# A change to a kernel

A Trainium2 kernel in Tile for eight cores. Each change is traced through the code before it is run; then its result is given, and at the end why.

## The inputs

From the reference program:

~~~python
kernel_name = 'mk_prb_d2_jaxref_r4_7aa8d6'
~~~

The reference program's inputs, by name, type and shape, before any split over the cores:

~~~text
L0_attn_x: bfloat16 [2, 2048, 256]
L0_attn_w_qkv: bfloat16 [256, 768]
L0_attn_w_out: bfloat16 [256, 256]
L0_ffn_w1: bfloat16 [1024, 256]
L0_ffn_b1: bfloat16 [1024]
L0_ffn_w2: bfloat16 [256, 1024]
L0_ffn_b2: bfloat16 [256]
L1_attn_time_mix_k: bfloat16 [256]
L1_attn_time_mix_v: bfloat16 [256]
L1_attn_time_mix_r: bfloat16 [256]
L1_attn_W_k: bfloat16 [256, 256]
L1_attn_W_v: bfloat16 [256, 256]
L1_attn_W_r: bfloat16 [256, 256]
L1_attn_W_o: bfloat16 [256, 256]
L1_attn_time_decay: bfloat16 [256]
L1_attn_time_first: bfloat16 [256]
L1_ffn_router: bfloat16 [256, 8]
L1_ffn_experts_gate: bfloat16 [8, 256, 128]
L1_ffn_experts_up: bfloat16 [8, 256, 128]
L1_ffn_experts_down: bfloat16 [8, 128, 256]
L1_ffn_shared_gate: bfloat16 [256, 256]
L1_ffn_shared_up: bfloat16 [256, 256]
L1_ffn_shared_down: bfloat16 [256, 256]
~~~

## The kernel

This version passes the check below.

~~~python
import numpy as np
import ml_dtypes
import concourse.bass as bass
import concourse.tile as tile
from concourse import mybir
F32 = mybir.dt.float32
BF = mybir.dt.bfloat16
I32 = mybir.dt.int32
ALU = mybir.AluOpType
ACTF = mybir.ActivationFunctionType
P = 128
NCH = 4
CH = 512
BLK = 128
HB = BLK + 1
SL = 130
GROUPS = [list(range(8))]
NEG = -1.0e30
def input_shard_spec():
    return {"L0_attn_x": ("core_a", None, None)}
def _tables():
    T, D = 2048, 16
    inv = 1.0 / (10000.0 ** (np.arange(0, D, 2, dtype=np.float32) / np.float32(D)))
    fr = np.outer(np.arange(T, dtype=np.float32), inv.astype(np.float32)).astype(np.float32)
    cos, sin = np.cos(fr).T, np.sin(fr).T
    c16 = np.repeat(cos, 2, axis=0)
    s16 = np.repeat(sin, 2, axis=0).copy()
    s16[0::2] *= -1.0
    tq = np.tile(np.concatenate([c16, s16], 0), (4, 1))
    tc_ = np.tile(c16, (8, 1))
    ts_ = np.tile(s16, (8, 1))
    return [np.ascontiguousarray(a).astype(ml_dtypes.bfloat16) for a in (tq, tc_, ts_)]
def kernel(tc, ins, outs):
    nc = tc.nc
    out = outs[0]
    V, S, G, PE, SY = nc.vector, nc.scalar, nc.gpsimd, nc.tensor, nc.sync
    pid = nc.partition_id()
    grp = pid // 4
    j = pid % 4
    tq_d, tc_d, ts_d = [nc.inline_tensor(a, name=n) for a, n in zip(_tables(), ("ropeq", "ropec", "ropes"))]
    ident_np = np.eye(P, dtype=np.float32).astype(ml_dtypes.bfloat16)
    tri_np = np.triu(np.ones((P, P), np.float32)).astype(ml_dtypes.bfloat16)
    cst_d = nc.inline_tensor(np.concatenate([ident_np, tri_np, np.ones((P, P), ml_dtypes.bfloat16) * ml_dtypes.bfloat16(1.0 / 256)], 1), name="cst")
    hm_np = np.ones((8, P, 4), np.float32)
    hm_np[0, :, 0] = 0.0
    hm_np[4, :, 0] = 0.0
    hm_d = nc.inline_tensor(hm_np, name="hmask")
    x = ins["L0_attn_x"][0]
    from contextlib import ExitStack
    ctx = ExitStack()
    with ctx:
        cp = ctx.enter_context(tc.sbuf_pool(name="const", bufs=1))
        wk = ctx.enter_context(tc.sbuf_pool(name="work", bufs=2))
        pp = ctx.enter_context(tc.sbuf_pool(name="probs", bufs=5))
        ps_s = ctx.enter_context(tc.psum_pool(name="ps_s", bufs=2))
        ps_pv = ctx.enter_context(tc.psum_pool(name="ps_pv", bufs=1))
        ps_mm = ctx.enter_context(tc.psum_pool(name="ps_mm", bufs=3))
        def mm_tile():
            return ps_mm.tile([P, 512], F32, name="mm")
        def tr_tile():
            t = ps_mm.tile([P, 1024], BF, name="trp", tag="mm")
            return t
        ET = mybir.EngineType
        ctx.enter_context(tc.manual_schedule(engines={ET.PE, ET.Activation, ET.DVE, ET.Pool, ET.SP}))
        def after(inst, dep):
            tc.add_manual_dep(inst.ins if hasattr(inst, "ins") else inst, (dep.ins if hasattr(dep, "ins") else dep).name,
                              mybir.DependencyInfo(mybir.DependencyClass.Sync, mybir.DependencyReason.DATA), reason="order")
        xo = cp.tile([P, 4, 256], BF, name="xo")
        for c in range(4):
            (SY if c == 0 else G).dma_start(out=xo[:, c, :], in_=x[bass.ds(j * BLK + CH * c, BLK), :])
        cst = cp.tile([P, 3 * P], BF, name="cst")
        SY.dma_start(out=cst[:], in_=cst_d[:, :])
        ident, tri, onesm = cst[:, 0:P], cst[:, P:2 * P], cst[:, 2 * P:3 * P]
        wqkv = ins["L0_attn_w_qkv"]
        wraw = cp.tile([P, 2, 3, 64], BF, name="wraw")
        for s in range(3):
            S.dma_start(out=wraw[:, :, s, :], in_=wqkv.rearrange("(k p) c -> p k c", p=P)[:, :, bass.ds(j * 64 + 256 * s, 64)])
        tq = cp.tile([P, 2048], BF, name="tq")
        tcos = cp.tile([P, 2048], BF, name="tcos")
        tsin = cp.tile([P, 2048], BF, name="tsin")
        def rope_load(c):
            for d, t in ((tq_d, tq), (tc_d, tcos), (ts_d, tsin)):
                SY.dma_start(out=t[:, CH * c:CH * (c + 1)], in_=d[:, CH * c:CH * (c + 1)])
        rope_load(0)
        w1n = cp.tile([P, 8, 256], BF, name="w1n")
        def mid_loads(dep):
            after(SY.dma_start(out=w1n[:], in_=ins["L0_ffn_w1"].rearrange("(n p) d -> p n d", p=P)), dep)
            rope_load(1)
        w2n = cp.tile([P, 2, 1024], BF, name="w2n")
        xh = cp.tile([4, 256], BF, name="xh")
        hm = cp.tile([P, 4], F32, name="hm")
        vecb = cp.tile([P, 24], BF, name="vecb")
        vec = cp.tile([P, 24], F32, name="vec")
        wn = cp.tile([P, 4, 2, 256], BF, name="wn")
        wout = cp.tile([P, 4, 256], BF, name="wout")
        gate = cp.tile([P, 2, 8, P], BF, name="gate")
        up = cp.tile([P, 2, 8, P], BF, name="up")
        down = cp.tile([P, 8, 256], BF, name="down")
        sgu = cp.tile([P, 2, 2, 256], BF, name="sgu")
        sdown = cp.tile([P, 2, 256], BF, name="sdown")
        rout = cp.tile([P, 2, 8], BF, name="rout")
        rout32 = cp.tile([P, 2, 8], F32, name="rout32")
        b1, b2 = vec[:, 0:8], vec[:, 8:10]
        mixv = [vec[:, 10 + 2 * i:12 + 2 * i] for i in range(3)]
        wdec, ufirst = vec[:, 16:18], vec[:, 18:20]
        def late_loads(dep):
            after(SY.dma_start(out=w2n[:], in_=ins["L0_ffn_w2"].rearrange("(n p) d -> p n d", p=P)), dep)
            rope_load(2)
            for i, n in enumerate(("W_k", "W_v", "W_r", "W_o")):
                SY.dma_start(out=wn[:, i, :, :], in_=ins["L1_attn_" + n].rearrange("(n p) d -> p n d", p=P))
            SY.dma_start(out=vecb[:, 0:8], in_=ins["L0_ffn_b1"].rearrange("(n p) -> p n", p=P))
            for i, n in enumerate(("L0_ffn_b2", "L1_attn_time_mix_k", "L1_attn_time_mix_v", "L1_attn_time_mix_r",
                                   "L1_attn_time_decay", "L1_attn_time_first")):
                SY.dma_start(out=vecb[:, 8 + 2 * i:10 + 2 * i], in_=ins[n].rearrange("(n p) -> p n", p=P))
            for hh in range(4):
                SY.dma_start(out=wout[32 * hh:32 * hh + 16, :, :],
                             in_=ins["L0_attn_w_out"].rearrange("(g r) c -> r g c", r=64)[16 * hh:16 * hh + 16, :, :])
            rope_load(3)
            SY.dma_start(out=xh[0:1, :], in_=x[bass.ds((j * BLK + 2047) % 2048, 1), :])
            for c in range(1, 4):
                SY.dma_start(out=xh[c:c + 1, :], in_=x[bass.ds(j * BLK + (CH * c - 1), 1), :])
            SY.dma_start(out=hm[:], in_=hm_d[bass.ds(pid, 1), :, :].rearrange("a p f -> (a p) f"))
            SY.dma_start(out=rout[:], in_=ins["L1_ffn_router"].rearrange("(k p) e -> p k e", p=P))
            for t, n in ((gate, "experts_gate"), (up, "experts_up")):
                for k in range(2):
                    SY.dma_start(out=t[:, k, :, :], in_=ins["L1_ffn_" + n][:, k * P:(k + 1) * P, :].rearrange("e p d -> p e d"))
            SY.dma_start(out=down[:], in_=ins["L1_ffn_experts_down"].rearrange("e p d -> p e d"))
            for i, n in enumerate(("shared_gate", "shared_up")):
                SY.dma_start(out=sgu[:, i, :, :], in_=ins["L1_ffn_" + n].rearrange("(k p) d -> p k d", p=P))
            SY.dma_start(out=sdown[:], in_=ins["L1_ffn_shared_down"].rearrange("(k p) d -> p k d", p=P))
        def rsqrt(vin, shape, pool, nm):
            hv = pool.tile(shape, F32, name=nm + "hv")
            ti = pool.tile(shape, I32, name=nm + "ti")
            y = pool.tile(shape, F32, name=nm + "y")
            a = pool.tile(shape, F32, name=nm + "a")
            V.tensor_scalar(hv[:], vin, 1.0, 1e-5, op0=ALU.mult, op1=ALU.add)
            V.tensor_scalar(ti[:], hv[:].bitcast(I32), 1, None, op0=ALU.logical_shift_right)
            V.tensor_scalar(y[:].bitcast(I32), ti[:], -1.0, float(0x5F3759DF), op0=ALU.mult, op1=ALU.add)
            V.tensor_scalar(hv[:], hv[:], -0.5, None, op0=ALU.mult)
            for _ in range(2):
                V.tensor_tensor(a[:], y[:], y[:], op=ALU.mult)
                V.tensor_tensor(a[:], a[:], hv[:], op=ALU.mult)
                V.scalar_tensor_tensor(y[:], a[:], 1.5, y[:], op0=ALU.add, op1=ALU.mult)
            return y
        wqk = cp.tile([P, 2, 3, 4, 32], BF, name="wqk")
        def wqk_prep():
            for k in range(2):
                q4 = wraw[:, k, 0, :].rearrange("p (h d) -> p h d", d=16)
                k4 = wraw[:, k, 1, :].rearrange("p (h d) -> p h d", d=16)
                for dst, lo, src, sw in ((0, 0, q4, 0), (0, 16, q4, 1), (1, 0, k4, 0), (1, 16, k4, 0), (2, 0, k4, 1), (2, 16, k4, 1)):
                    o = wqk[:, k, dst, :, lo:lo + 16]
                    if sw:
                        G.tensor_copy(o[:, :, 0:16:2], src[:, :, 1:16:2])
                        V.tensor_copy(o[:, :, 1:16:2], src[:, :, 0:16:2])
                    else:
                        (V if lo == 0 else G).tensor_copy(o, src)
        qT = cp.tile([P, 2048], BF, name="qT")
        kT = cp.tile([P, 2048], BF, name="kT")
        vv = cp.tile([P, 16, 4, 32], BF, name="vv")
        xs = [cp.tile([P, 2, P], BF, name=f"xs{c}") for c in range(4)]
        xg = [cp.tile([P, 8, 2, P], BF, name=f"xg{c}") for c in range(4)]
        xlast = cp.tile([P, 40, 2], BF, name="xlast")
        eps = cp.tile([P, 1], F32, name="eps")
        V.memset(eps[:], 1e-5)
        def ownln(c0, c1):
            n_ = c1 - c0
            st = wk.tile([P, n_, 6], F32, name=f"st{c0}", bufs=1)
            mv = wk.tile([P, n_, 2], F32, name=f"mv{c0}", bufs=1)
            for n in range(n_):
                V.bn_stats(st[:, n, :], xo[:, c0 + n, :])
            for n in range(n_):
                V.bn_aggr(mv[:, n, :], st[:, n, :])
            rs = wk.tile([P, n_], F32, name=f"rs{c0}", bufs=1)
            S.activation(rs[:], mv[:, :, 1], ACTF.Sqrt, bias=eps[:])
            V.reciprocal(rs[:], rs[:])
            xn = wk.tile([P, n_, 256], BF, name=f"xn{c0}", bufs=1)
            for n in range(n_):
                V.tensor_scalar(xn[:, n, :], xo[:, c0 + n, :], mv[:, n, 0:1], rs[:, n:n + 1], op0=ALU.subtract, op1=ALU.mult)
            for n in range(n_):
                tp = tr_tile()
                for m in range(2):
                    PE.transpose(tp[:, m * P:(m + 1) * P], xn[:, n, m * P:(m + 1) * P], ident)
                last = S.copy(xs[c0 + n][:], tp[:, 0:256].rearrange("p (m t) -> p m t", m=2))
            return last
        def xgather(c):
            with tc.collective(replica_groups=GROUPS, shared_outs=[xg[c][:]], sems=1) as cc:
                (sem,) = cc.sems
                inc = cc.remote_dma_broadcast_einops(xg[c][:], xs[c][:], remote_sem=sem, repeat="R p k t -> S p R k t")
                cc.wait_inc(sem, inc, acquire=[xg[c][:]])
        def xlast_copy(c):
            return G.tensor_copy(xlast[:, 8 + 8 * c:16 + 8 * c, :], xg[c][:, :, :, P - 1])
        def prep(c):
            tcols = slice(CH * c, CH * (c + 1))
            def xr(k):
                return xg[c][:, bass.ds(grp * 4, 4), k, :]
            def proj(w):
                pt = mm_tile()
                for k in range(2):
                    PE.matmul(pt[:], lhsT=wqk[:, k, w, :, :].rearrange("p h d -> p (h d)"), rhs=xr(k), start=(k == 0), stop=(k == 1))
                return pt
            V.tensor_tensor(qT[:, tcols], proj(0)[:], tq[:, tcols], op=ALU.mult)
            yield 0
            ka = wk.tile([P, CH], BF, name="ka", bufs=1)
            V.tensor_tensor(ka[:], proj(1)[:], tcos[:, tcols], op=ALU.mult)
            yield 0
            kb = wk.tile([P, CH], BF, name="kb", bufs=1)
            V.tensor_tensor(kb[:], proj(2)[:], tsin[:, tcols], op=ALU.mult)
            V.tensor_tensor(kT[:, tcols], ka[:], kb[:], op=ALU.add)
            yield 0
            pv = mm_tile()
            for n in range(4):
                for k in range(2):
                    PE.matmul(pv[:, n * 64:(n + 1) * 64], lhsT=xg[c][:, bass.ds(grp * 4 + n, 1), k, :].rearrange("p a t -> p (a t)"), rhs=wraw[:, k, 2, :],
                              start=(k == 0), stop=(k == 1))
            V.tensor_copy(vv[:, 4 * c:4 * c + 4, :, 0:16], pv[:, 0:256].rearrange("p (n h d) -> p n h d", n=4, h=4))
            yield 0
        osend = [cp.tile([P, 8, SL], BF, name=f"osend{i}") for i in range(2)]
        ohalo = cp.tile([P, 1], BF, name="ohalo")
        V.memset(ohalo[:], 0.0)
        recvs = [cp.tile([P, 8, SL], BF, name=f"recv{i}") for i in range(4)]
        pvts = {}
        def qk(c, kb, hp):
            r = kb - 4 * c
            qs = 128 * r if r > 0 else 0
            n = 512 - qs
            sc = ps_s.tile([P, 2, 512], F32, name="sc")
            for h2 in range(2):
                h = 2 * hp + h2
                PE.matmul(sc[:, h2, 0:n], lhsT=kT[32 * h:32 * h + 32, kb * P:(kb + 1) * P],
                          rhs=qT[32 * h:32 * h + 32, CH * c + qs:CH * (c + 1)], start=True, stop=True)
            pr = pp.tile([P, 2, 512], BF, name="pr")
            S.activation(pr[:, :, 0:n], sc[:, :, 0:n], ACTF.Exp, scale=0.25)
            if r >= 0:
                G.affine_select(out=pr[:, :, 0:P], in_=pr[:, :, 0:P], pattern=[[0, 2], [1, P]], compare_op=ALU.is_ge,
                                fill=0.0, base=0, channel_multiplier=-1)
            return pr
        def pv_mm(c, kb, prs):
            r = kb - 4 * c
            qs = 128 * r if r > 0 else 0
            n = 512 - qs
            if kb == 0:
                pvts[c] = ps_pv.tile([P, 512], F32, name="pvt")
            pvt = pvts[c]
            for hp in range(2):
                for h2 in range(2):
                    h = 2 * hp + h2
                    PE.matmul(pvt[32 * h:32 * h + 32, qs:512], lhsT=vv[:, kb, h, :], rhs=prs[hp][:, h2, 0:n],
                              start=(kb == 0), stop=(kb == 4 * c + 3), skip_group_check=True)
        def norm(c):
            pvt = pvts[c]
            ot = wk.tile([P, 16, 32], F32, name="ot", bufs=1)
            V.transpose(ot[:].rearrange("p b r -> p (b r)"), pvt[:])
            rc = wk.tile([P, 16], F32, name="rc")
            V.reciprocal(rc[:], ot[:, :, 16])
            V.tensor_tensor(on[:, :, 0:16], ot[:, :, 0:16], rc[:].unsqueeze(2).to_broadcast([P, 16, 16]), op=ALU.mult)
            yield 0
            ob = wk.tile([P, 512], BF, name="ob", bufs=1)
            V.transpose(ob[:], on[:].rearrange("p b r -> p (b r)"))
            os_ = osend[c % 2]
            own = os_[:, bass.ds(grp * 4, 4), :]
            V.tensor_copy(own[:, :, 1:HB], ob[:].rearrange("p (s t) -> p s t", s=4))
            V.tensor_copy(own[:, 1:4, 0:1], ob[:].rearrange("p (s t) -> p s t", s=4)[:, 0:3, P - 1:P])
            V.tensor_copy(own[:, 0:1, 0:1], ohalo[:].unsqueeze(1))
            V.tensor_copy(ohalo[:], ob[:, 511:512])
            rv = recvs[c]
            with tc.collective(replica_groups=GROUPS, shared_outs=[rv[:]], sems=1) as cc:
                (sem,) = cc.sems
                inc = cc.remote_dma_broadcast_einops(rv[:], os_[:], remote_sem=sem, rearrange="R p S t -> S p R t")
                cc.wait_inc(sem, inc, acquire=[rv[:]])
            yield 0
        w1T = cp.tile([P, 2, 1024], BF, name="w1T")
        w2T = cp.tile([P, 8, 256], BF, name="w2T")
        al1 = cp.tile([P, 8], F32, name="al1")
        wAB = cp.tile([P, 3, 2, 2, 256], BF, name="wAB")
        woT = cp.tile([P, 2, 256], BF, name="woT")
        woc = cp.tile([P, 4, 256], BF, name="woc")
        fb = cp.tile([P, 2, 4, HB], F32, name="fb")
        fbc = cp.tile([P, 2, 4, HB], F32, name="fbc")
        wdec_rep = cp.tile([P, 2, P], F32, name="wdec_rep")
        w128 = cp.tile([P, 2, 4], F32, name="w128")
        wcum = cp.tile([P, 2, P], F32, name="wcum")
        uwc = cp.tile([P, 8], F32, name="uwc")
        on = cp.tile([P, 16, 32], BF, name="on")
        al2 = cp.tile([P, 2], F32, name="al2")
        om = cp.tile([P, 6], F32, name="om")
        fbb = cp.tile([P, 2, 4, HB], BF, name="fbb")
        def memsets():
            for t in osend:
                V.memset(t[:], 0.0)
            V.memset(vv[:, :, :, 16:32], 1.0)
            V.memset(on[:, :, 16:32], 0.0)
            V.memset(xlast[:, 0:8, :], 0.0)
            V.memset(wout[:], 0.0)
            V.memset(zz[:], 0.0)
        sg1, sg2 = w1n, w2n
        def w1sign():
            V.tensor_reduce(al1[:], w1n[:], axis=mybir.AxisListType.X, op=ALU.add, apply_absolute_value=True)
            S.activation(sg1[:], w1n[:], ACTF.Sign)
        def wprep():
            for n in range(8):
                V.tensor_scalar(sg1[:, n, :], sg1[:, n, :], al1[:, n:n + 1], 1.0 / 256, op0=ALU.mult, op1=ALU.mult)
            yield 0
            for m in range(2):
                tp = tr_tile()
                for n in range(8):
                    PE.transpose(tp[:, n * P:(n + 1) * P], sg1[:, n, m * P:(m + 1) * P], ident)
                V.tensor_copy(w1T[:, m, :], tp[:])
                yield 0
            V.tensor_reduce(al2[:], w2n[:], axis=mybir.AxisListType.X, op=ALU.add, apply_absolute_value=True)
            S.activation(sg2[:], w2n[:], ACTF.Sign)
            yield 0
            for n in range(2):
                V.tensor_scalar(sg2[:, n, :], sg2[:, n, :], al2[:, n:n + 1], 1.0 / 1024, op0=ALU.mult, op1=ALU.mult)
            for n in range(2):
                tp = tr_tile()
                for kk in range(8):
                    PE.transpose(tp[:, kk * P:(kk + 1) * P], sg2[:, n, kk * P:(kk + 1) * P], ident)
                V.tensor_copy(w2T[:, :, n * P:(n + 1) * P], tp[:].rearrange("p (k d) -> p k d", k=8))
                yield 0
        def wprep2():
            V.tensor_copy(vec[:, 0:20], vecb[:, 0:20])
            V.tensor_scalar(om[:], vec[:, 10:16], -1.0, 1.0, op0=ALU.mult, op1=ALU.add)
            for i in range(4):
                tp = tr_tile()
                for m in range(2):
                    for n in range(2):
                        PE.transpose(tp[:, m * 256 + n * P:m * 256 + (n + 1) * P], wn[:, i, n, m * P:(m + 1) * P], ident)
                for m in range(2):
                    src = tp[:, m * 256:(m + 1) * 256]
                    if i == 3:
                        V.tensor_scalar(woT[:, m, :], src, 0.5 / (1.0 + 1e-9), None, op0=ALU.mult)
                    else:
                        V.tensor_scalar(wAB[:, i, 0, m, :], src, mixv[i][:, m:m + 1], None, op0=ALU.mult)
                        V.tensor_scalar(wAB[:, i, 1, m, :], src, om[:, 2 * i + m:2 * i + m + 1], None, op0=ALU.mult)
                yield 0
            rsum = wk.tile([P, 4], F32, name="rsum", bufs=1)
            V.tensor_reduce(rsum[:], wout[:], axis=mybir.AxisListType.X, op=ALU.add)
            V.tensor_scalar(rsum[:], rsum[:], 1.0 / 256, None, op0=ALU.mult)
            for g in range(4):
                V.tensor_scalar(woc[:, g, :], wout[:, g, :], rsum[:, g:g + 1], None, op0=ALU.subtract)
            yield 0
            for m in range(2):
                V.tensor_scalar(wdec_rep[:, m, :], zz[:], wdec[:, m:m + 1], None, op0=ALU.add)
                V.tensor_tensor_scan(wcum[:, m, :], wdec_rep[:, m, :], zz[:], 0.0, op0=ALU.add, op1=ALU.add)
            V.tensor_scalar(w128[:], wdec_rep[:, :, 0:4], 128.0, None, op0=ALU.mult)
            uw = wk.tile([P, 2], F32, name="uw", bufs=1)
            V.tensor_tensor(uw[:], wdec, ufirst, op=ALU.add)
            V.tensor_scalar(uwc[:, 0:2], uw[:], 30.0, None, op0=ALU.add)
            V.tensor_scalar(uwc[:, 2:4], uw[:], -30.0, None, op0=ALU.add)
            V.tensor_scalar(uwc[:, 4:6], uw[:], -0.5, None, op0=ALU.mult)
            V.tensor_scalar(uwc[:, 6:8], wdec, -1.0, None, op0=ALU.mult)
            V.tensor_copy(rout32[:], rout[:])
            V.tensor_scalar(sdown[:], sdown[:], 0.5, None, op0=ALU.mult)
            yield 0
        def ffn_in():
            for c in range(4):
                G.tensor_copy(xno[:, :, c, 1:HB], xs[c][:])
                G.tensor_copy(xno[:, :, c, 0:1], xlast[:, bass.ds(grp * 4 + (j + 3) % 4 + (j + 3) // 4 * 8 + 8 * c, 1), :].rearrange("p a k -> p k a"))
            yield 0
            for m in range(2):
                tp = tr_tile()
                for c in range(4):
                    PE.transpose(tp[:, c * P:(c + 1) * P], xo[:, c, m * P:(m + 1) * P], ident)
                PE.transpose(tp[:, 512:516], xh[:, m * P:(m + 1) * P], ident[0:4, 0:4])
                V.tensor_copy(xoT[:, m, :, 1:HB], tp[:, 0:512].rearrange("p (c t) -> p c t", c=4))
                V.tensor_copy(xoT[:, m, :, 0:1], tp[:, 512:516].unsqueeze(2))
                yield 0
        xno = wk.tile([P, 2, 4, HB], BF, name="xno", bufs=1)
        xoT = wk.tile([P, 2, 4, HB], BF, name="xoT", bufs=1)
        hg = wk.tile([P, 8, 2, 2 * HB], BF, name="hg", bufs=1)
        def ffn_hidden():
            for m in range(8):
                ph = ps_s.tile([P, 2, 512], F32, name="sc")
                for half in range(2):
                    for k in range(2):
                        PE.matmul(ph[:, half, 0:2 * HB], lhsT=w1T[:, k, m * P:(m + 1) * P],
                                  rhs=xno[:, k, 2 * half:2 * half + 2, :].rearrange("p c t -> p (c t)"), start=(k == 0), stop=(k == 1))
                S.activation(hg[:, m, :, :], ph[:, :, 0:2 * HB], ACTF.Gelu, bias=b1[:, m:m + 1])
        def ffn_out():
            for half in range(2):
                for n in range(2):
                    pf = mm_tile()
                    for k in range(8):
                        PE.matmul(pf[:, 0:2 * HB], lhsT=w2T[:, k, n * P:(n + 1) * P], rhs=hg[:, k, half, :], start=(k == 0), stop=(k == 7))
                    V.scalar_tensor_tensor(fb[:, n, 2 * half:2 * half + 2, :].rearrange("p c t -> p (c t)"), pf[:, 0:2 * HB], b2[:, n:n + 1],
                                           xoT[:, n, 2 * half:2 * half + 2, :].rearrange("p c t -> p (c t)"), op0=ALU.add, op1=ALU.add)
                    V.tensor_copy(fbb[:, n, 2 * half:2 * half + 2, :].rearrange("p c t -> p (c t)"), fb[:, n, 2 * half:2 * half + 2, :].rearrange("p c t -> p (c t)"))
                    yield 0
                pm = mm_tile()
                for n in range(2):
                    PE.matmul(pm[:, 0:2 * HB], lhsT=onesm, rhs=fbb[:, n, 2 * half:2 * half + 2, :].rearrange("p c t -> p (c t)"), start=(n == 0), stop=(n == 1))
                for n in range(2):
                    V.tensor_tensor(fbc[:, n, 2 * half:2 * half + 2, :].rearrange("p c t -> p (c t)"),
                                    fb[:, n, 2 * half:2 * half + 2, :].rearrange("p c t -> p (c t)"), pm[:, 0:2 * HB], op=ALU.subtract)
                yield 0
        pcar = cp.tile([P, 2, 1], F32, name="pcar")
        qcar = cp.tile([P, 2, 1], F32, name="qcar")
        zz = cp.tile([P, P], F32, name="zz")
        V.memset(pcar[:], NEG)
        V.memset(qcar[:], 0.0)
        ql = cp.tile([P, 2, P + 1], F32, name="ql")
        qa = cp.tile([P, 2, P + 1], F32, name="qa")
        V.memset(ql[:, :, 0:1], 0.0)
        V.memset(qa[:, :, 0:1], 1.0)
        def exchange(src, shape, nm):
            dst = wk.tile([P, 8] + shape, F32, name=nm)
            with tc.collective(replica_groups=GROUPS, shared_outs=[dst[:]], sems=1) as cc:
                (sem,) = cc.sems
                inc = cc.remote_dma_broadcast_einops(dst[:], src[:], remote_sem=sem, repeat="R p f -> S p R f")
                cc.wait_inc(sem, inc, acquire=[dst[:]])
            return dst
        def piece(c):
            rv = recvs[c]
            tail = c == 3
            own = [rv[:, bass.ds(grp * 4 + r, 1), :].rearrange("p a t -> p (a t)") for r in range(4)]
            pa = mm_tile()
            for n in range(2):
                for r in range(4):
                    PE.matmul(pa[:, n * 256:n * 256 + HB], lhsT=woc[:, r, n * P:(n + 1) * P], rhs=own[r][:, 0:HB], start=(r == 0), stop=(r == 3))
            xc = wk.tile([P, 2, HB], F32, name="xc")
            V.tensor_tensor(xc[:], pa[:].rearrange("p (n t) -> p n t", n=2)[:, :, 0:HB], fbc[:, :, c, :], op=ALU.add)
            sq = wk.tile([P, 2, HB], BF, name="sq")
            V.tensor_tensor(sq[:], xc[:], xc[:], op=ALU.mult)
            yield 1.3
            pvr = mm_tile()
            for n in range(2):
                PE.matmul(pvr[:, 0:1], lhsT=sq[:, n, 1:HB], rhs=onesm[:, 0:1], start=(n == 0), stop=(n == 1))
            for n in range(2):
                PE.matmul(pvr[:, 1:2], lhsT=sq[:, n, 0:1].to_broadcast([P, P]), rhs=onesm[:, 0:1], start=(n == 0), stop=(n == 1))
            rs = rsqrt(pvr[:, 0:2], [P, 2], wk, "l1")
            rsh = wk.tile([P, 2], BF, name="rsh")
            V.tensor_copy(rsh[:, 0:1], rs[:, 0:1])
            V.tensor_tensor(rsh[:, 1:2], rs[:, 0:1], rsh[:, 0:1], op=ALU.subtract)
            yield 2.6
            prs = mm_tile()
            for i in range(2):
                PE.matmul(prs[:, 0:P], lhsT=rsh[:, i:i + 1].to_broadcast([P, P]), rhs=ident, start=(i == 0), stop=(i == 1))
            rsb = prs[:, 0:P].unsqueeze(1).to_broadcast([P, 2, P])
            xb = wk.tile([P, 2, HB], BF, name="xn1b")
            V.tensor_tensor(xb[:, :, 1:HB], xc[:, :, 1:HB], rsb, op=ALU.mult)
            if c == 0:
                V.tensor_scalar(xb[:, :, 0], xc[:, :, 0], rs[:, 1:2], hm[:, 0:1], op0=ALU.mult, op1=ALU.mult)
            else:
                V.tensor_scalar(xb[:, :, 0], xc[:, :, 0], rs[:, 1:2], None, op0=ALU.mult)
            xnf = wk.tile([P, 2, P], F32, name="xn1f")
            V.tensor_tensor(xnf[:], xc[:, :, 1:HB], rsb, op=ALU.mult)
            yield 1.3
            pkv, pr3 = mm_tile(), mm_tile()
            for i in range(3):
                for e in range(2):
                    o = pr3[:, e * P:(e + 1) * P] if i == 2 else pkv[:, (2 * i + e) * P:(2 * i + e + 1) * P]
                    first = True
                    for m in range(2):
                        for ab in range(2):
                            PE.matmul(o, lhsT=wAB[:, i, ab, m, e * P:(e + 1) * P],
                                      rhs=xb[:, m, (1 - ab):(1 - ab) + P], start=first, stop=(m == 1 and ab == 1))
                            first = False
                if i == 0:
                    yield 0
                if i == 1:
                    kv = wk.tile([P, 2, 2, P], F32, name="kv")
                    V.tensor_copy(kv[:].rearrange("p a e t -> p (a e t)"), pkv[:])
                    kk, v_ = kv[:, 0], kv[:, 1]
                    pl = wk.tile([P, 2, P + 1], F32, name="pl")
                    for m in range(2):
                        V.tensor_tensor_scan(pl[:, m, 1:], wdec_rep[:, m, :], kk[:, m, :], NEG, op0=ALU.add, op1=ALU.max)
                    pe_ = wk.tile([P, 2], F32, name="pend")
                    V.tensor_copy(pe_[:], pl[:, :, P])
                    pall = exchange(pe_, [2], "pall")
                    yield 0
            for m in range(2):
                PE.matmul(pr3[:, 256:264], lhsT=xnf[:, m, :], rhs=rout32[:, m, :], start=(m == 0), stop=(m == 1))
            rt = wk.tile([P, 2, P], F32, name="rt")
            S.activation(rt[:], pr3[:, 0:256].rearrange("p (e t) -> p e t", e=2), ACTF.Tanh, scale=0.5)
            lg = wk.tile([P, 8], F32, name="lg")
            V.tensor_copy(lg[:], pr3[:, 256:264])
            kw = wk.tile([P, 2, P], F32, name="kw", bufs=1)
            for m in range(2):
                V.tensor_scalar(kw[:, m, :], kk[:, m, :], uwc[:, 6 + m:7 + m], None, op0=ALU.add)
            acts = wk.tile([P, 10, P], BF, name="acts")
            def gu(g, which):
                units = list(range(4 * g, min(4 * g + 4, 10)))
                pt = mm_tile()
                for ui, u in enumerate(units):
                    for k in range(2):
                        lt = (gate, up)[which][:, k, u, :] if u < 8 else sgu[:, which, k, (u - 8) * P:(u - 7) * P]
                        PE.matmul(pt[:, ui * P:(ui + 1) * P], lhsT=lt, rhs=xb[:, k, 1:HB], start=(k == 0), stop=(k == 1))
                return pt
            def gate_act(g, pg):
                w = 512 if g < 2 else 256
                th = wk.tile([P, 512], BF, name="th")
                S.activation(th[:, 0:w], pg[:, 0:w], ACTF.Tanh, scale=0.5)
                s1 = wk.tile([P, 512], BF, name="s1")
                V.scalar_tensor_tensor(s1[:, 0:w], th[:, 0:w], 1.0, pg[:, 0:w], op0=ALU.add, op1=ALU.mult)
                return s1
            def up_act(g, s1, pu):
                w = 512 if g < 2 else 256
                units = list(range(4 * g, min(4 * g + 4, 10)))
                V.tensor_tensor(acts[:, units[0]:units[0] + len(units), :].rearrange("p e t -> p (e t)"), s1[:, 0:w], pu[:, 0:w], op=ALU.mult)
            yield 0
            t8 = wk.tile([P, 8], F32, name="t8")
            V.max(t8[:], lg[:])
            nm = wk.tile([P, 1], F32, name="nm")
            V.tensor_scalar(nm[:], t8[:, 0:1], -1.0, None, op0=ALU.mult)
            pg = gu(0, 0)
            yield 0.5
            ex = wk.tile([P, 8], F32, name="ex")
            sm = wk.tile([P, 1], F32, name="sm")
            S.activation(ex[:], lg[:], ACTF.Exp, bias=nm[:], accum_out=sm[:])
            s1 = gate_act(0, pg)
            pu = gu(0, 1)
            yield 0.5
            chain = wk.tile([P, 2, 5], F32, name="pchain")
            V.tensor_copy(chain[:, :, 0:1], pcar[:])
            for m in range(2):
                V.tensor_tensor_scan(chain[:, m, 1:5], w128[:, m, :], pall[:, bass.ds(grp * 4, 4), m], chain[:, m, 0:1], op0=ALU.add, op1=ALU.max)
            V.tensor_copy(pl[:, :, 0:1], chain[:, :, bass.ds(j, 1)])
            for m in range(2):
                V.scalar_tensor_tensor(pl[:, m, 1:P], wcum[:, m, 0:P - 1], pl[:, m, 0:1], pl[:, m, 1:P], op0=ALU.add, op1=ALU.max)
            d2 = wk.tile([P, 2, P], F32, name="d2", bufs=1)
            V.tensor_tensor(d2[:], pl[:, :, 0:P], kw[:], op=ALU.subtract)
            ee = wk.tile([P, 3, 2, P], F32, name="ee", bufs=1)
            V.tensor_scalar(ee[:, 0], d2[:], 0.0, -30.0, op0=ALU.min, op1=ALU.max)
            V.tensor_scalar(ee[:, 1], d2[:], 0.0, 30.0, op0=ALU.max, op1=ALU.min)
            sp, sn, th1 = ee[:, 0], ee[:, 1], ee[:, 2]
            for m in range(2):
                V.tensor_scalar(th1[:, m, :], d2[:, m, :], uwc[:, m:m + 1], uwc[:, 2 + m:3 + m], op0=ALU.min, op1=ALU.max)
            V.tensor_copy(pcar[:], chain[:, :, 4:5])
            yield 1.6
            S.activation(ee[:, 0], ee[:, 0], ACTF.Exp)
            S.activation(ee[:, 1], ee[:, 1], ACTF.Exp, scale=-1.0)
            for m in range(2):
                S.activation(th1[:, m, :], th1[:, m, :], ACTF.Tanh, scale=0.5, bias=uwc[:, 4 + m:5 + m])
            up_act(0, s1, pu)
            pg = gu(1, 0)
            yield 0.9
            snv = wk.tile([P, 2, P], F32, name="snv", bufs=1)
            V.tensor_tensor(snv[:], sn, v_, op=ALU.mult)
            for m in range(2):
                V.tensor_tensor_scan(ql[:, m, 1:], sp[:, m, :], snv[:, m, :], 0.0, op0=ALU.mult, op1=ALU.add)
                V.tensor_tensor_scan(qa[:, m, 1:], sp[:, m, :], zz[:], 1.0, op0=ALU.mult, op1=ALU.add)
            qe = wk.tile([P, 4], F32, name="qe")
            V.tensor_copy(qe[:, 0:2], qa[:, :, P])
            V.tensor_copy(qe[:, 2:4], ql[:, :, P])
            qall = exchange(qe, [4], "qall")
            yield 0
            s1 = gate_act(1, pg)
            pu = gu(1, 1)
            yield 0
            gg = wk.tile([P, 2, P], F32, name="gg", bufs=1)
            V.tensor_tensor(gg[:], ql[:, :, 0:P], v_, op=ALU.subtract)
            V.scalar_tensor_tensor(gg[:], th1, 1.0, gg[:], op0=ALU.add, op1=ALU.mult)
            V.scalar_tensor_tensor(gg[:], gg[:], 0.5, v_, op0=ALU.mult, op1=ALU.add)
            V.scalar_tensor_tensor(gg[:], rt[:], 1.0, gg[:], op0=ALU.add, op1=ALU.mult)
            up_act(1, s1, pu)
            pg = gu(2, 0)
            yield 0
            V.reciprocal(sm[:], sm[:])
            cf = wk.tile([P, 8], F32, name="cf")
            V.scalar_tensor_tensor(cf[:], lg[:], t8[:, 1:2], ex[:], op0=ALU.is_ge, op1=ALU.mult)
            cfb = wk.tile([P, 8], BF, name="cfb")
            V.tensor_scalar(cfb[:], cf[:], sm[:], 0.5, op0=ALU.mult, op1=ALU.mult)
            hh = wk.tile([P, 2, P], F32, name="hh", bufs=1)
            V.scalar_tensor_tensor(hh[:], th1, 1.0, qa[:, :, 0:P], op0=ALU.add, op1=ALU.mult)
            V.scalar_tensor_tensor(hh[:], rt[:], 1.0, hh[:], op0=ALU.add, op1=ALU.mult)
            s1 = gate_act(2, pg)
            pu = gu(2, 1)
            yield 0.6
            cB = wk.tile([P, 8, P], BF, name="cB", bufs=1)
            for hf in range(2):
                pc = mm_tile()
                for e4 in range(4):
                    e = hf * 4 + e4
                    PE.matmul(pc[:, e4 * P:(e4 + 1) * P], lhsT=cfb[:, e:e + 1].to_broadcast([P, P]), rhs=ident, start=True, stop=True)
                (S.copy if tail else V.tensor_copy)(cB[:, 4 * hf:4 * hf + 4, :].rearrange("p e t -> p (e t)"), pc[:])
                (V if tail else G).tensor_tensor(acts[:, 4 * hf:4 * hf + 4, :], acts[:, 4 * hf:4 * hf + 4, :], cB[:, 4 * hf:4 * hf + 4, :], op=ALU.mult)
                if hf == 0:
                    up_act(2, s1, pu)
                yield 0
            qch = wk.tile([P, 2, 5], F32, name="qch")
            V.tensor_copy(qch[:, :, 0:1], qcar[:])
            for m in range(2):
                V.tensor_tensor_scan(qch[:, m, 1:5], qall[:, bass.ds(grp * 4, 4), m], qall[:, bass.ds(grp * 4, 4), 2 + m], qch[:, m, 0:1],
                                     op0=ALU.mult, op1=ALU.add)
            qi = wk.tile([P, 2, 1], F32, name="qi")
            V.tensor_scalar(qi[:], qch[:, :, bass.ds(j, 1)], 0.5, None, op0=ALU.mult)
            y = wk.tile([P, 2, P], BF, name="y")
            for m in range(2):
                V.scalar_tensor_tensor(y[:, m, :], hh[:, m, :], qi[:, m, :], gg[:, m, :], op0=ALU.mult, op1=ALU.add)
            V.tensor_copy(qcar[:], qch[:, :, 4:5])
            yield 0
            po = mm_tile()
            for r in range(4):
                PE.matmul(po[:, 0:256], lhsT=own[r][:, 1:HB], rhs=wout[:, r, :], start=(r == 0), stop=False, skip_group_check=True)
            for k in range(2):
                PE.matmul(po[:, k * P:(k + 1) * P], lhsT=fbb[:, k, c, 1:HB], rhs=ident, start=False, stop=False, skip_group_check=True)
            yield 0
            for e in range(8):
                PE.matmul(po[:, 0:256], lhsT=acts[:, e, :], rhs=down[:, e, :], start=False, stop=False, skip_group_check=True)
                if e == 3:
                    yield 0
            yield 0
            for k in range(2):
                PE.matmul(po[:, 0:256], lhsT=acts[:, 8 + k, :], rhs=sdown[:, k, :], start=False, stop=False, skip_group_check=True)
            for k in range(2):
                PE.matmul(po[:, 0:256], lhsT=y[:, k, :], rhs=woT[:, k, :], start=False, stop=(k == 1), skip_group_check=True)
            fo = wk.tile([P, 256], BF, name="fo")
            V.tensor_copy(fo[:], po[:, 0:256])
            fall = wk.tile([P, 8, 256], BF, name="fall")
            with tc.collective(replica_groups=GROUPS, shared_outs=[fall[:]], sems=1) as cc:
                (sem,) = cc.sems
                inc = cc.remote_dma_broadcast_einops(fall[:], fo[:], remote_sem=sem, repeat="R p f -> S p R f")
                cc.wait_inc(sem, inc, acquire=[fall[:]])
            for b in range(2):
                SY.dma_start(out=out[b, CH * c:CH * (c + 1), :].rearrange("(r p) f -> p r f", p=P), in_=fall[:, 4 * b:4 * b + 4, :])
            yield 0
        def run(*gens):
            for g in gens:
                for _ in g:
                    pass
        wz = cp.tile([P, 512], BF, name="wz")
        V.memset(wz[:], 0.0)
        pwz = ps_pv.tile([P, 512], F32, name="pvt")
        def warm(n):
            for _ in range(n):
                PE.matmul(pwz[:], lhsT=wz[:, 0:P], rhs=wz[:], start=True, stop=True, skip_group_check=True)
        warm(8)
        dep0 = ownln(0, 1)
        memsets()
        mid_loads(dep0)
        xgather(0)
        wqk_prep()
        warm(6)
        ownln(1, 4)
        for c in range(1, 4):
            xgather(c)
        run(prep(0))
        HALF = 0.95
        clock = [0.0]
        active = []
        def add(*gens):
            for g in gens:
                active.append([clock[0], g])
        def pump():
            for ent in active:
                if ent[0] <= clock[0] + 1e-6:
                    try:
                        d = next(ent[1])
                        ent[0] = clock[0] + HALF + d
                    except StopIteration:
                        active.remove(ent)
                        pump()
                    return
        def chain_(*gens):
            for g in gens:
                yield from g
        def start1():
            for c in range(4):
                dep = xlast_copy(c)
            late_loads(dep)
            w1sign()
            yield 0
        prev = None
        for c in range(4):
            if c == 0:
                add(chain_(prep(1)))
            elif c == 1:
                add(chain_(prep(2), prep(3), ffn_in()), chain_(wprep(), wprep2()))
            elif c == 2:
                for ent in list(active):
                    run(ent[1])
                active.clear()
                ffn_hidden()
                add(chain_(ffn_out(), piece(0)))
            else:
                add(chain_(piece(1), piece(2)))
            for kb in range(4 * c + 4):
                if (c, kb) == (0, 2):
                    run(start1())
                prs = [qk(c, kb, 0)]
                clock[0] += HALF
                pump()
                prs.append(qk(c, kb, 1))
                if prev is not None:
                    pv_mm(*prev)
                    if prev[0] != c:
                        run(norm(c - 1))
                prev = (c, kb, prs)
                clock[0] += HALF
                pump()
        pv_mm(*prev)
        run(norm(3))
        rest = [e[1] for e in active] + [piece(3)]
        while rest:
            for g in list(rest):
                try:
                    next(g)
                except StopIteration:
                    rest.remove(g)
~~~

## The check

Each version is built for the chip and then run in the instruction-level simulator with its race detector on. The run must end, and the outputs must be finite and agree with the reference within bounds. A version can fail by a data race, a semaphore race, a deadlock, NaN or inf, wrong values, a read of memory that it has not written, or a refusal by the build. The simulator fills memory that was never written with NaN and refuses most reads of bytes that still belong to an earlier tile. Tile gives a tile its slot at its first write; tiles of one tag take their slots in the order in which the code first writes them, while other ready work may be reordered; a deadlock over slots is found when the kernel is built. The race detector takes semaphore waits and drains, with what follows from them, as order. Queue order serves between TensorE's matmuls and transposes, except in the row-tile case below; on another engine it does not order a compute instruction's write after an earlier compute instruction's read, whatever the distance. It also counts as data races, when nothing orders them, two engines on one PSUM bank and 32-partition quadrant, reads included; two matmuls from different row tiles of one tiling mode into one bank and quadrant; and two Pool instructions in which different Q7 cores both read or both write the same 16 partitions, the cores being counted from each operand's start partition. A wait on an engine's compute instruction covers its earlier compute instructions. Most reads of SBUF or PSUM bytes last written under another tensor's name are refused, padding included.

## Change 1, to the kernel above

~~~diff
--- before.py
+++ after.py
@@ -217,7 +217,7 @@
         osend = [cp.tile([P, 8, SL], BF, name=f"osend{i}") for i in range(2)]
         ohalo = cp.tile([P, 1], BF, name="ohalo")
         V.memset(ohalo[:], 0.0)
-        recvs = [cp.tile([P, 8, SL], BF, name=f"recv{i}") for i in range(4)]
+        recvs = [cp.tile([P, 8, SL], BF, name=f"recv{i}") for i in range(3)]
         pvts = {}
         def qk(c, kb, hp):
             r = kb - 4 * c
@@ -262,7 +262,7 @@
             V.tensor_copy(own[:, 1:4, 0:1], ob[:].rearrange("p (s t) -> p s t", s=4)[:, 0:3, P - 1:P])
             V.tensor_copy(own[:, 0:1, 0:1], ohalo[:].unsqueeze(1))
             V.tensor_copy(ohalo[:], ob[:, 511:512])
-            rv = recvs[c]
+            rv = recvs[c % 3]
             with tc.collective(replica_groups=GROUPS, shared_outs=[rv[:]], sems=1) as cc:
                 (sem,) = cc.sems
                 inc = cc.remote_dma_broadcast_einops(rv[:], os_[:], remote_sem=sem, rearrange="R p S t -> S p R t")
@@ -368,8 +368,8 @@
         xno = wk.tile([P, 2, 4, HB], BF, name="xno", bufs=1)
         xoT = wk.tile([P, 2, 4, HB], BF, name="xoT", bufs=1)
         hg = wk.tile([P, 8, 2, 2 * HB], BF, name="hg", bufs=1)
-        def ffn_hidden():
-            for m in range(8):
+        def ffn_hidden(m):
+            if True:
                 ph = ps_s.tile([P, 2, 512], F32, name="sc")
                 for half in range(2):
                     for k in range(2):
@@ -398,10 +398,11 @@
         zz = cp.tile([P, P], F32, name="zz")
         V.memset(pcar[:], NEG)
         V.memset(qcar[:], 0.0)
-        ql = cp.tile([P, 2, P + 1], F32, name="ql")
-        qa = cp.tile([P, 2, P + 1], F32, name="qa")
-        V.memset(ql[:, :, 0:1], 0.0)
-        V.memset(qa[:, :, 0:1], 1.0)
+        qls = [cp.tile([P, 2, P + 1], F32, name=f"ql{i}") for i in range(2)]
+        qas = [cp.tile([P, 2, P + 1], F32, name=f"qa{i}") for i in range(2)]
+        for i in range(2):
+            V.memset(qls[i][:, :, 0:1], 0.0)
+            V.memset(qas[i][:, :, 0:1], 1.0)
         def exchange(src, shape, nm):
             dst = wk.tile([P, 8] + shape, F32, name=nm)
             with tc.collective(replica_groups=GROUPS, shared_outs=[dst[:]], sems=1) as cc:
@@ -410,8 +411,9 @@
                 cc.wait_inc(sem, inc, acquire=[dst[:]])
             return dst
         def piece(c):
-            rv = recvs[c]
+            rv = recvs[c % 3]
             tail = c == 3
+            ql, qa = qls[c % 2], qas[c % 2]
             own = [rv[:, bass.ds(grp * 4 + r, 1), :].rearrange("p a t -> p (a t)") for r in range(4)]
             pa = mm_tile()
             for n in range(2):
@@ -445,8 +447,10 @@
             xnf = wk.tile([P, 2, P], F32, name="xn1f")
             V.tensor_tensor(xnf[:], xc[:, :, 1:HB], rsb, op=ALU.mult)
             yield 1.3
-            pkv, pr3 = mm_tile(), mm_tile()
+            pkv = mm_tile()
             for i in range(3):
+                if i == 2:
+                    pr3 = mm_tile()
                 for e in range(2):
                     o = pr3[:, e * P:(e + 1) * P] if i == 2 else pkv[:, (2 * i + e) * P:(2 * i + e + 1) * P]
                     first = True
@@ -519,7 +523,7 @@
                 V.scalar_tensor_tensor(pl[:, m, 1:P], wcum[:, m, 0:P - 1], pl[:, m, 0:1], pl[:, m, 1:P], op0=ALU.add, op1=ALU.max)
             d2 = wk.tile([P, 2, P], F32, name="d2", bufs=1)
             V.tensor_tensor(d2[:], pl[:, :, 0:P], kw[:], op=ALU.subtract)
-            ee = wk.tile([P, 3, 2, P], F32, name="ee", bufs=1)
+            ee = wk.tile([P, 3, 2, P], F32, name="ee")
             V.tensor_scalar(ee[:, 0], d2[:], 0.0, -30.0, op0=ALU.min, op1=ALU.max)
             V.tensor_scalar(ee[:, 1], d2[:], 0.0, 30.0, op0=ALU.max, op1=ALU.min)
             sp, sn, th1 = ee[:, 0], ee[:, 1], ee[:, 2]
@@ -547,7 +551,7 @@
             s1 = gate_act(1, pg)
             pu = gu(1, 1)
             yield 0
-            gg = wk.tile([P, 2, P], F32, name="gg", bufs=1)
+            gg = wk.tile([P, 2, P], F32, name="gg")
             V.tensor_tensor(gg[:], ql[:, :, 0:P], v_, op=ALU.subtract)
             V.scalar_tensor_tensor(gg[:], th1, 1.0, gg[:], op0=ALU.add, op1=ALU.mult)
             V.scalar_tensor_tensor(gg[:], gg[:], 0.5, v_, op0=ALU.mult, op1=ALU.add)
@@ -560,13 +564,13 @@
             V.scalar_tensor_tensor(cf[:], lg[:], t8[:, 1:2], ex[:], op0=ALU.is_ge, op1=ALU.mult)
             cfb = wk.tile([P, 8], BF, name="cfb")
             V.tensor_scalar(cfb[:], cf[:], sm[:], 0.5, op0=ALU.mult, op1=ALU.mult)
-            hh = wk.tile([P, 2, P], F32, name="hh", bufs=1)
+            hh = wk.tile([P, 2, P], F32, name="hh")
             V.scalar_tensor_tensor(hh[:], th1, 1.0, qa[:, :, 0:P], op0=ALU.add, op1=ALU.mult)
             V.scalar_tensor_tensor(hh[:], rt[:], 1.0, hh[:], op0=ALU.add, op1=ALU.mult)
             s1 = gate_act(2, pg)
             pu = gu(2, 1)
             yield 0.6
-            cB = wk.tile([P, 8, P], BF, name="cB", bufs=1)
+            cB = wk.tile([P, 8, P], BF, name="cB")
             for hf in range(2):
                 pc = mm_tile()
                 for e4 in range(4):
@@ -606,7 +610,7 @@
                 PE.matmul(po[:, 0:256], lhsT=y[:, k, :], rhs=woT[:, k, :], start=False, stop=(k == 1), skip_group_check=True)
             fo = wk.tile([P, 256], BF, name="fo")
             V.tensor_copy(fo[:], po[:, 0:256])
-            fall = wk.tile([P, 8, 256], BF, name="fall")
+            fall = wk.tile([P, 8, 256], BF, name="fall", bufs=1)
             with tc.collective(replica_groups=GROUPS, shared_outs=[fall[:]], sems=1) as cc:
                 (sem,) = cc.sems
                 inc = cc.remote_dma_broadcast_einops(fall[:], fo[:], remote_sem=sem, repeat="R p f -> S p R f")
@@ -635,65 +639,97 @@
         for c in range(1, 4):
             xgather(c)
         run(prep(0))
-        HALF = 0.95
+        HALF = 1.0
+        LAG = 4
         clock = [0.0]
         active = []
-        def add(*gens):
-            for g in gens:
-                active.append([clock[0], g])
-        def pump():
-            for ent in active:
-                if ent[0] <= clock[0] + 1e-6:
-                    try:
-                        d = next(ent[1])
-                        ent[0] = clock[0] + HALF + d
-                    except StopIteration:
-                        active.remove(ent)
-                        pump()
-                    return
-        def chain_(*gens):
-            for g in gens:
-                yield from g
+        class Filler:
+            def __init__(self, gen, lead=None):
+                self.gen, self.lead, self.at, self.n, self.done = gen, lead, clock[0], 0, False
+            def ready(self):
+                if self.at > clock[0] + 1e-6:
+                    return False
+                return self.lead is None or self.lead.done or (self.lead.n >= self.n + LAG and not getattr(self, "wait_all", False))
+            def step(self):
+                try:
+                    d = next(self.gen)
+                    self.at = clock[0] + HALF + d
+                    self.n += 1
+                except StopIteration:
+                    self.done = True
+                    active.remove(self)
+        def add(gen, lead=None):
+            f = Filler(gen, lead)
+            active.append(f)
+            return f
+        def pump(n=1):
+            got = 0
+            while got < n:
+                for f in active:
+                    if f.ready():
+                        f.step()
+                        if not f.done:
+                            got += 1
+                        break
+                else:
+                    return got
+            return got
+        def drain(fillers):
+            for f in fillers:
+                while not f.done:
+                    f.step()
+        def dummy(n=1):
+            for _ in range(n):
+                pt = mm_tile()
+                PE.matmul(pt[:], lhsT=wz[:, 0:P], rhs=wz[:], start=True, stop=True, skip_group_check=True)
         def start1():
             for c in range(4):
                 dep = xlast_copy(c)
             late_loads(dep)
-            w1sign()
-            yield 0
         prev = None
+        pcs = []
         for c in range(4):
             if c == 0:
-                add(chain_(prep(1)))
+                must = [add(prep(1))]
             elif c == 1:
-                add(chain_(prep(2), prep(3), ffn_in()), chain_(wprep(), wprep2()))
+                w1sign()
+                f1, f2, f3 = add(wprep()), add(prep(2)), add(ffn_in())
+                must = [f1, f2, f3]
             elif c == 2:
-                for ent in list(active):
-                    run(ent[1])
-                active.clear()
-                ffn_hidden()
-                add(chain_(ffn_out(), piece(0)))
+                must = [add(prep(3))]
+                w2 = add(wprep2())
+                for m in range(8):
+                    ffn_hidden(m)
+                    clock[0] += HALF
+                    pump(1)
+                fo_ = add(ffn_out())
+                drain([w2])
+                pcs.append(add(piece(0), fo_))
+                pcs[0].lead, pcs[0].wait_all = fo_, True
             else:
-                add(chain_(piece(1), piece(2)))
+                must = []
             for kb in range(4 * c + 4):
                 if (c, kb) == (0, 2):
-                    run(start1())
+                    start1()
                 prs = [qk(c, kb, 0)]
                 clock[0] += HALF
-                pump()
+                if not pump(1):
+                    dummy(1)
                 prs.append(qk(c, kb, 1))
                 if prev is not None:
                     pv_mm(*prev)
                     if prev[0] != c:
                         run(norm(c - 1))
+                        if c >= 2:
+                            pcs.append(add(piece(c - 1), pcs[-1]))
                 prev = (c, kb, prs)
                 clock[0] += HALF
-                pump()
+                if not pump(2):
+                    dummy(1)
+            drain(must)
         pv_mm(*prev)
         run(norm(3))
-        rest = [e[1] for e in active] + [piece(3)]
-        while rest:
-            for g in list(rest):
-                try:
-                    next(g)
-                except StopIteration:
-                    rest.remove(g)
+        pcs.append(add(piece(3), pcs[-1]))
+        while active:
+            clock[0] += HALF
+            pump(2)
~~~

### Trace

1. Hunks in order.
 - `recvs`: four tiles become three, indexed `c % 3`, in `norm` and `piece`.
 - `ffn_hidden(m)`: one m per call, emitted from the main loop.
 - `ql`/`qa`: two copies each, chosen by `c % 2`, with column 0 set in both.
 - `pr3`: its `mm_tile()` moves to i == 2 (PSUM tag `mm`, 3 slots).
 - `ee`, `gg`, `hh`, `cB`: from one slot to the pool's 2. `fall`: from 2 slots to 1.
 - Driver: `HALF` 1.0, `LAG` 4, `Filler`, `pump(n)`, `drain`, `dummy` (an `mm` tile and a matmul on `wz`). `w1sign` moves to c == 1, `prep(3)` and `wprep2` to c == 2, and pieces are chained by lag.

2. `recvs`. `norm(3)` writes `recvs[0]` again; `piece(0)` reads it in its first segment (`own[r][:, 0:HB]`) and in the `po` segment. Is `piece(0)` fully emitted before `norm(3)`? That needs the clock, run in step 3. `recvs[1]` and `recvs[2]` are written once each.

3. Piece segments, counted by yields: s0 `pa`; s1 `pvr`; s2 `xb`; s3 i=0; s4 i=1 and `pall`; s5 `pr3`, `kw`; s6 `pg`; s7 `pu`; s8 `ee`; s9 `up_act(0)`; s10 `qall`; s11; s12 `gg`; s13 `hh`; s14 and s15 `cB`; s16 `y`; s17 to s19 `po`; s20 `fo`, `fall`.
 Ticks from c == 2, kb 0: odd ticks pump 1, even ticks pump 2. `ffn_out` takes t1 to t6 and ends at t7, where `piece(0)` does s0. Its delays then give s1 at t10, s2 at t14, s3 at t17, s4 at t18, s8 at t24 (end of c == 2), s9 at t27, s13 at t32, s20 at t40, and the end at t41.
 c == 3 runs t25 to t56 and `norm(3)` follows. So both reads of `recvs[0]` are emitted before the rewrite, under the same tile name. The local reuse closes. The cross-core ready signal lies inside `tc.collective`, whose body is not printed; the finding does not rest on it.

4. Do three pieces overlap, against two slots of `xb`, `rt` and `acts`? `piece(1)` does s0 at t18, s2 at t26, s5 at t33, s8 at t38. `piece(2)` becomes eligible after t30, but `pump` takes earlier entries first, so its s0 falls at t40, in the same pump as `piece(0)`'s s20. Likewise `piece(1)` ends at t55, and `piece(3)` starts at t57. Only two pieces hold tiles at once, so two slots suffice.

5. One-slot tiles between two pieces. The follower's segment n runs after the leader's n+3.
 - `kw` lives s5 to s8: follower s5 comes after leader s8. Closed.
 - `d2` and `snv` live inside one segment. `fall` is only in s20.
 - `ee` lives s8 to s13 and the follower's s8 may come after s11, which is what the second slot covers. `gg` and `hh` reach s16, likewise covered.
 - `pcar` is written in s8 and `qcar` in s16, in piece order under the lag.

6. PSUM tag `mm`, 3 slots. Across yields one piece holds at most one tile: `pkv` after s3, `pg` or `pu` from s6 to s13, `po` from s17 to s19. Two pieces hold two, and a third slot serves the transient `pc`, `pvr` or `dummy` tile. In s14 `pc` is copied out before `up_act(2)` frees `pu`: 1 + 1 + 1 = 3 slots. Moving `pr3`'s `mm_tile()` later does not change the count, since a tile takes its slot at its first write. No slot cycle appears.
 `dummy` reads `wz`, set by `V.memset(wz[:], 0.0)` before the loop, and writes fp32 into its own bank. Legal.

7. Moved work, c == 0 and c == 1. `w1sign` reads `w1n`, loaded by `mid_loads` earlier. `wprep` reads `w2n`, loaded by `late_loads` at (0, 2). `prep(2)` and `ffn_in` are drained by `drain(must)` before c == 2. `w1T`, `w2T`, `xno` and `xoT` are therefore written before `ffn_hidden` and `ffn_out`. `prep(3)` is only needed at c == 3.

8. What else does `ffn_hidden` read? `S.activation(hg[:, m, :, :], ph[:, :, 0:2 * HB], ACTF.Gelu, bias=b1[:, m:m + 1])`, where `b1` is `vec[:, 0:8]`. Who writes `vec`? The DMAs of `late_loads` fill `vecb`, another tile. The only write of `vec` is `V.tensor_copy(vec[:, 0:20], vecb[:, 0:20])`, the first line of `wprep2`.
 Before the change, `wprep2` was chained behind `wprep` at c == 1, and `run(ent[1])` exhausted it at c == 2 ahead of `ffn_hidden()`. Now it is added at c == 2 as `w2 = add(wprep2())`, and a generator executes nothing until stepped.

9. The loop `for m in range(8): ffn_hidden(m); clock[0] += HALF; pump(1)` by hand, with active = [prep(3), w2].
 - m=0: `ffn_hidden(0)` is emitted first, reading `vec[:, 0:1]`. The pump then steps `prep(3)` (yield 1), with `at` = clock + 1.
 - m=1, 2, 3: Gelu reads columns 1, 2, 3; `prep(3)` is ready at each tick and takes yields 2, 3, 4.
 - m=4: Gelu reads column 4. The pump meets `prep(3)`'s StopIteration, which is not counted, and then takes `w2`'s first step. Here `vec` is written for the first time.
 - m=5 to 7: these reads come after the write. `drain([w2])` follows the loop.
 So five Gelu biases, m = 0 to 4, precede the only write of `vec`.

10. Could reordering rescue it? `tc.manual_schedule` names PE, Activation, DVE, Pool and SP, so these engines keep the written order. A read traced before the write also has no producer to depend on; at most the later copy is ordered after the reads. No memset touches `vec`: `memsets()` covers `osend`, `vv`, `on`, `xlast`, `wout` and `zz`. The read is of bytes never written under that name, on every schedule and every core.

11. Other readers of what `wprep2` writes: `ffn_out` (`b2`) and `piece` (`woc`, `wAB`, `wdec_rep`, `w128`, `wcum`, `uwc`, `woT`, `rout32`, `sdown`) come after `drain([w2])`. These close, so only `b1` is exposed.

12. Weighing. Slots, banks and the `recvs` reuse hold by the counts above. The certain fault is `bias=b1[:, m:m + 1]` for m = 0 to 4 ahead of the first write of `vec`. The tile has no slot before that write, and any bytes there are unwritten or another tile's. If the read were let through, NaN in `hg` would follow, but the read itself is met first. A refusal at the build for the unwritten tile would be the same fault. The forecast is a read of memory that was never written.

Verdict before the run: it reads memory that it has not written, or goes out of bounds (chance of passing: 3 in 100).

### Result

The version read memory that it had not written, or went out of bounds.

~~~text
concourse.bass_interp.WorkerFailure: Worker process crashed during simulation: 1 (exit code 1), 3 (exit code 1), 5 (exit code 1), 6 (exit code 1), 7 (exit code 1), 8 (exit code 1)
Worker 1 raised RuntimeError: Attempt to read data for sbuf tensor vec_143 (id: 17) accessed memory that's uninitialized
(The other workers' errors are in this exception's `raised`, and on stderr.)
~~~

## Trying a fix

Steps 8 and 9 found this fault: `vec_143` is the tile `vec`, whose columns 0 to 4 the Gelu biases read before `wprep2` first steps. The copy must precede `ffn_hidden(0)`; moving it alone keeps the rest of `wprep2` interleaved. Step 11 closes the other readers.

~~~diff
--- before.py
+++ after.py
@@ -319,5 +319,4 @@
                 yield 0
         def wprep2():
-            V.tensor_copy(vec[:, 0:20], vecb[:, 0:20])
             V.tensor_scalar(om[:], vec[:, 10:16], -1.0, 1.0, op0=ALU.mult, op1=ALU.add)
             for i in range(4):
@@ -698,4 +697,5 @@
             elif c == 2:
                 must = [add(prep(3))]
+                V.tensor_copy(vec[:, 0:20], vecb[:, 0:20])
                 w2 = add(wprep2())
                 for m in range(8):
~~~

The copy now precedes every reader of `vec`, and the DMAs that fill `vecb[:, 0:20]` are emitted earlier, in `late_loads` at (0, 2). No tile, yield or slot is added, so the clock counts stay. The remaining risk is a fault hidden behind this one: piece overlap on two-slot tags, three `mm` slots, or the second use of `recvs[0]` and the one-slot `fall`. The counts in steps 3 to 6 favour a pass. Chance of passing: 81 in 100.

The patched version passed the check.

The pass bears out the cause. The patch cures the fault; the version was not run on a chip. It gives up only the stepping of that one copy between other work, and no further place needs mending. "The counts in steps 3 to 6 favour a pass" leaned on step 4's two-piece limit, which is false: three pieces are open from t28. The run tested the slots and `recvs` only in the check.

## Why change 1 failed

The rule is the check's own: memory must be written before it is read. The order comes from the code. Before the change, `run(ent[1])` exhausted `wprep2` ahead of `ffn_hidden()`, and that protected the bias. A chip would be harmed too (not run): ScalarE computes `func(scale * in + bias)`, as the Trainium skill's page on ScalarE activation LUTs states, so five hidden blocks would take leftover bytes as their bias.

The trace in hindsight. The forecast was right; steps 8 and 9 decided it.

Step 4 is false in part. "`piece(1)` does s0 at t18, s2 at t26, s5 at t33": s2 falls at t25 and s5 at t32. "its s0 falls at t40": `piece(0)` is not ready at t28, so that `pump(2)` steps `piece(1)` s3 and then `piece(2)` s0; t40 is its s2. It is thus eligible at t28 already, not "after t30". "Only two pieces hold tiles at once" is thus false: three are open from t28. Early `piece(2)` segments reuse slots of `xc` and `sq` that `piece(0)` has finished with.

The patched version keeps this driver, which settles the slot and `recvs` doubts in the check.

To carry over. When a block is turned into a generator stepped between other work, list every tile whose first write lies inside it, and check that each reader, emitted by a direct call or by another generator, comes after the step that performs that write.
